# A change to a kernel

A Trainium2 kernel in raw Bass. Each change is traced through the code before it is run; then its result is given, and at the end why.

## The inputs

From the reference program:

~~~python
kernel_name = 'mk_gnn_resnorm_d2_gnn_r32_5162a4'
~~~

The reference program's inputs, by name, type and shape:

~~~text
x: float32 [50000, 128]
src: int32 [25000]
dst: int32 [25000]
edge_attr_128: float32 [25000, 128]
L0_gnn_Wl0: float32 [128, 128]
L0_gnn_bl0: float32 [128]
L0_gnn_Wr0: float32 [128, 128]
L0_gnn_Wl1: float32 [128, 128]
L0_gnn_bl1: float32 [128]
L0_gnn_Wr1: float32 [128, 128]
L0_gnn_Wl2: float32 [128, 128]
L0_gnn_bl2: float32 [128]
L0_gnn_Wr2: float32 [128, 128]
L1_gnn_Wq: float32 [128, 128]
L1_gnn_Wk: float32 [128, 128]
L1_gnn_Wv: float32 [128, 128]
L1_gnn_Wek: float32 [128, 128]
L1_gnn_Wev: float32 [128, 128]
L1_gnn_W_exp: float32 [8, 8]
L1_gnn_W_out: float32 [128, 128]
~~~

## The kernel

This version passes the check below. Parts that the changes do not touch are left out, as marked.

~~~python
from contextlib import ExitStack
import concourse.bass as bass
from concourse import mybir
F32 = mybir.dt.float32
I32 = mybir.dt.int32
BF16 = mybir.dt.bfloat16
ALU = mybir.AluOpType
ACT = mybir.ActivationFunctionType
P = 128
TPC = 4
CH = P * TPC
U = 8
LINE = 256
SORT = P * LINE
# ... lines 15 to 18 left out
class At:
    def __init__(self, phase, j, u, last=False, per=U):
        self.phase, self.j, self.u, self.last, self.per = phase, j, u, last, per
    def index(self):
        return self.j * self.per + self.u
    def slot(self, n):
        return self.u % n
    def use(self, n):
# ... lines 27 to 32 stand in the diff
        return At(self.phase, self.j, self.u // n, self.last, self.per // n)
class Signal:
    def __init__(self, semaphore, name, buffers, by, phases, credit=None):
# ... lines 36 to 41 left out
        for name, chunks in self.phases:
# ... lines 43 to 48 left out
    def of(self, c):
        return self.sems[c.slot(self.n)]
    def after(self, c, ago=0):
        assert ago % self.n == 0
        return (c.use(self.n) + (self._had(c.phase, c.slot(self.n), False) + 1 - ago // self.n + self.credit)) * self.by
    def free(self, c):
        return self.after(c, self.buffers)
    def earlier(self, eng, c, chunks):
        for slot in range(self.n):
            had = self._had(c.phase, slot, False) + -(-(chunks - 1 - slot) // self.n)
            eng.wait_ge(self.sems[slot], (had + self.credit) * self.by)
# ... lines 60 to 72 stand in the diff
        for u in range(U):
            for n, f in stages:
                f(At(phase, j, u + n))
    for s in range(whole * U, count):
        single(s)
def take(ap, start, n):
    return ap[start:start + n] if isinstance(start, int) else ap[bass.ds(start, n)]
def take_cols(ap, start, n):
    return ap[:, start:start + n] if isinstance(start, int) else ap[:, bass.ds(start, n)]
def by_tile(ap):
    return ap.rearrange("p (t d) -> p t d", t=TPC)
def gnn_kernel(nc, x, src, dst, ea, Wl0, bl0, Wr0, Wl1, bl1, Wr1, Wl2, bl2, Wr2,
               Wq, Wk, Wv, Wek, Wev, Wexp, Wout, out):
    N, D = x.shape
    E = src.shape[0]
    H = Wexp.shape[0]
# ... lines 89 to 99 stand in the diff
    eae = dram("edge_attr_with_dst", (E, XW))
    xp = dram("x_prime", (N, D))
    attended = dram("attended", (EP, D))
    prod_table = [dram(f"mean_product{i}", (EP + P, D)) for i in range(3)]
# ... lines 104 to 106 left out
    with ExitStack() as ctx:
# ... lines 108 to 111 left out
        bank = [ctx.enter_context(nc.psum_tensor(f"bank{i}", [P, CH], F32)) for i in range(8)]
        ident = sb("ident", [P, P])
# ... lines 114 to 116 left out
        wraw = sb("wraw", [P, 12, D])
        wt = sb("wt", [P, 9, D])
        wexp_rows = sb("wexp_rows", [P, H])
        wexp_rep = sb("wexp_rep", [P, H, HD])
        bcol = sb("bcol", [P, 2])
        b2 = sb("b2", [3, D])
        b2part = sb("b2part", [3, 3, D], BF16)
        b2rest = sb("b2rest", [3, 2, D])
        b2mask = sb("b2mask", [3, 3, D], BF16)
        b2row = sb("b2row", [3, TPC, D], BF16)
        ones3 = sb("ones3", [3, P], BF16)
        hsrc = sb("hsrc", [P, EP])
        carved = [0]
        def part(shape, dt=F32):
            n = 1
            for k in shape:
                n *= k
            ap = hsrc[:, carved[0]:carved[0] + n]
            carved[0] += n
            names = " ".join("abcd"[:len(shape)])
            if len(shape) > 1:
                ap = ap.rearrange(f"p ({names}) -> p {names}", **dict(zip("abcd", shape[:-1])))
            return ap if dt == F32 else ap.bitcast(dt)
# ... lines 140 to 150 left out
        value = part([8, LINE])
        carry_row = sb("carry_row", [1, 3, P + 1])
        carry_col = sb("carry_col", [P, 1])
        col_f = sb("col_f", [P, 2, LINE])
# ... lines 155 to 163 stand in the diff
        idx_c = sb("idx_c", [P, U, TPC], I32)
        idx_d = sb("idx_d", [P, U, TPC], I32)
        lval = sb("lval", [P, U, TPC])
        flag = sb("flag", [P, 4, CH])
        h0, h1, h2 = (sb(f"h{i}", [P, 2, CH]) for i in range(3))
        seg = sb("seg", [P, 2, CH])
        prod = sb("prod", [P, 4, TPC, D])
# ... lines 171 to 178 left out
        PL = part([U, 3, TPC, D])
        carved[0] = 0
        GP = part([U, TPC, D])
        GD = part([U, TPC, D])
# ... lines 183 to 195 left out
        (W_L0, W_R0, W_L1, W_R1, W_L2, W_R2, W_V, W_OUT, W_Q, W_K, W_EK, W_EV) = range(12)
        W_FILES = [Wl0, Wr0, Wl1, Wr1, Wl2, Wr2, Wv, Wout, Wq, Wk, Wek, Wev]
        T_L, T_R, T_V, T_VO, T_NOUT = (0, 2, 4), (1, 3, 5), 6, 7, 8
        V_SRC_A, V_DST_A, V_PUT_A, V_ID_B, V_SRC_B, V_PUT_B, V_POS, V_INV = range(8)
        go = sem("go")
        held = {e: sem(f"held_{e}") for e in ("sp", "pool", "dve")}
        pool_const = sem("pool_const")
        keys_loaded = sem("keys_loaded")
        w_loaded = sem("w_loaded")
        small_loaded = sem("small_loaded")
        dve_step = sem("dve_step")
        const_ready = sem("const_ready")
        w_turned = sem("w_turned")
        w_ready = sem("w_ready")
        vo_done = sem("vo_done")
# ... lines 211 to 221 left out
        all_out = sem("all_out")
        signals = []
# ... lines 224 to 230 stand in the diff
        MEANS = [(f"mean{i}", NC) for i in range(3)]
        CHAIN = [("dense", NN), ("dst", NC)]
        NODES = [("dense", NN), ("attend", NN)]
        NORM = [("dense", NN), ("dst", NC), ("attend", 3 * NC)]
# ... lines 235 to 241 left out
        m_h = signal("m_h", 2, 1, MEANS)
# ... lines 243 to 250 left out
        t_done, t_kept = signal("t_done", 2, 1, CHAIN), signal("t_kept", 2, 1, CHAIN)
        u1_done, u1_kept = signal("u1_done", 2, 1, CHAIN), signal("u1_kept", 2, 1, CHAIN)
        u2_done, u2_kept = signal("u2_done", 2, 1, CHAIN), signal("u2_kept", 2, 1, CHAIN)
        y_done = signal("y_done", 2, 1, NORM)
        added0 = signal("added0", 2, 1, DST)
        added = signal("added", 2, 1, NORM)
# ... lines 257 to 290 left out
        def wait_normed(eng, c):
            sig, what, _ = normed_by(c)
            eng.wait_ge(sig.of(what), sig.after(what))
        def wait_norm_slot(eng, c):
            sig, what, ago = normed_by(c)
            eng.wait_ge(sig.of(what), sig.after(what, ago))
        def hold(eng, name):
            eng.sem_inc(held[name], 1)
        def file_rows(table, rows, c):
            return take(table, rows - CH if c.last else c.index() * CH, CH).rearrange("(q t) d -> q t d", t=TPC)
        def sorted_rows(table, c):
# ... lines 302 to 307 stand in the diff
                plan.append(("turn", 0))
            for b in range(k - 1, -1, -1):
# ... lines 310 to 316 left out
        def _(sp):
# ... lines 318 to 324 left out
            for w, row in enumerate((dst, src)):
                sp.dma_start(kin[0:whole, w, :], row[0:whole * LINE].rearrange("(p f) -> p f", f=LINE)).then_inc(keys_loaded, 16)
                sp.dma_start(kin[whole:whole + 1, w, 0:E - whole * LINE], row[whole * LINE:E].rearrange("(a f) -> a f", a=1)).then_inc(keys_loaded, 16)
            for i, w in enumerate(W_FILES):
                sp.dma_start(wraw[:, i, :], w).then_inc(w_loaded, 16)
            for h in range(H):
                sp.dma_start(wexp_rows[HD * h:HD * (h + 1), :], Wexp[h:h + 1, :].to_broadcast([HD, H])).then_inc(small_loaded, 16)
            for i, b in enumerate((bl0, bl1)):
                sp.dma_start(bcol[:, i:i + 1], b.rearrange("(p a) -> p a", a=1)).then_inc(small_loaded, 16)
            sp.dma_start(b2[:, :], bl2.rearrange("(a n) -> a n", a=1).to_broadcast([3, D])).then_inc(small_loaded, 16)
            for i in range(2):
                sp.dma_start(prod_table[i][EP:EP + P, :], zrow[:, :]).then_inc(zero_out, 16)
# ... lines 337 to 357 stand in the diff
            sp.wait_ge(keys_out, 32)
            sp.wait_ge(zero_out, 16 * 6)
            for w in range(2):
                for side in range(2):
                    sp.dma_start(near[:, w, side, :], key_row[w][2 * side:2 * side + SORT].rearrange("(p f) -> p f", f=LINE)).then_inc(near_in, 16)
# ... lines 363 to 366 left out
            def x_load(c):
                sp.wait_ge(added.of(c), added.after(c, U))
                sp.dma_start(XN[:, c.slot(U), :, :], file_rows(x, N, c)).then_inc(x_in.of(c), 16)
            def x_store(c):
                if c.last:
# ... lines 372 to 378 stand in the diff
                sp.dma_start(flag[:, c.slot(4), :], on_all(reset_row if c.phase == "attend" else same_row, c)).then_inc(flag_in.of(c), 16)
            def prod_store(c):
# ... lines 381 to 388 stand in the diff
                hold(sp, "sp")
                sp.wait_ge(added.of(c), added.after(c, U))
                hold(sp, "sp")
# ... lines 392 to 395 left out
            def node_load(half):
                def f(c):
                    node, item = c.item(2, half), c.item(3, 2 * half)
                    sp.wait_ge(added.of(item), added.after(item, 3 * U // 2))
                    sp.dma_start(XN[:, node.slot(U), :, :], file_rows(xp, N, node)).then_inc(x_in.of(node), 16)
                return f
            def att_store(i):
                def f(c):
                    item = c.item(3, i)
                    if item.last:
                        x_out.earlier(sp, item, 3 * NC)
                    wait_normed(sp, item)
# ... lines 408 to 413 stand in the diff
            def rest_load(c):
                sp.wait_ge(put_free.of(c), put_free.after(c, U))
                hold(sp, "sp")
                sp.dma_start(XN[:, c.slot(U), :, :], sorted_rows(attended, c)).then_inc(x_in.of(c), 16)
# ... lines 418 to 421 left out
        def _(pool):
            pool.wait_ge(go, 1)
            pool.memset(ident[:, :], 0.0).then_inc(pool_const, 1)
            pool.wait_ge(pool_const, 1)
            pool.affine_select(out=ident[:, :], in_=ident[:, :], compare_op=ALU.not_equal, fill=1.0, base=0,
                               pattern=[[-1, P]], channel_multiplier=1).then_inc(pool_const, 1)
# ... lines 428 to 441 stand in the diff
                return f
            def gather(buf, table, idx, width, c, sig):
# ... lines 444 to 449 left out
            def lk_stage(c):
                pool.tensor_copy(lval[:, c.slot(4), :], take_cols(col_f[:, 0, :], c.index() * TPC, TPC))
                pool.tensor_copy(idx_a[:, c.slot(4), :], take_cols(col_i[:, V_PUT_A, :], c.index() * TPC, TPC)).then_inc(idx_ready.of(c), 1)
            def lk_put(c):
                pool.wait_ge(idx_ready.of(c), idx_ready.after(c))
                hold(pool, "pool")
                for t in range(TPC):
                    pool.indirect_dma_start(xe, bass.IndirectOffsetOnAxis(ap=idx_a[:, c.slot(4), t:t + 1], axis=0),
                                            lval[:, c.slot(4), t:t + 1], None, element_offset=D,
                                            bounds_check=N - 1, oob_is_err=False).then_inc(put_done.of(c), 16)
# ... lines 460 to 464 left out
            def mean_stage(c):
                pool.wait_ge(m_turned.of(c), m_turned.after(c, U))
                cols = col_i[:, V_SRC_A, :] if c.phase == "mean0" else lookup[:, :]
                pool.tensor_copy(idx_a[:, c.slot(U), :], take_cols(cols, c.index() * TPC, TPC)).then_inc(idx_ready.of(c), 1)
# ... lines 469 to 484 left out
            def dst_stage(c):
                pool.wait_ge(t_done.of(c), t_done.after(c, U))
                hold(pool, "pool")
                pool.tensor_copy(idx_a[:, c.slot(U), :], take_cols(col_i[:, V_DST_A, :], c.index() * TPC, TPC)).then_inc(idx_ready.of(c), 1)
            def dst_gather(c):
                pool.wait_ge(idx_ready.of(c), idx_ready.after(c))
                pool.wait_ge(added.of(c), added.after(c, U))
                hold(pool, "pool")
                gather(GX, x, idx_a, D, c, gathered)
            def put_stage(c):
                cols = col_i[:, V_PUT_A if c.phase == "dst" else V_PUT_B, :]
                pool.tensor_copy(idx_b[:, c.slot(U), :], take_cols(cols, c.index() * TPC, TPC)).then_inc(put_ready.of(c), 1)
            def put(c):
                pool.wait_ge(put_ready.of(c), put_ready.after(c))
                if c.phase == "dst":
                    pool.wait_ge(n_done.of(c), n_done.after(c))
                    table, rows = xp, normed[:, c.slot(4), :, :]
                else:
                    pool.wait_ge(x_in.of(c), x_in.after(c))
                    table, rows = out, XN[:, c.slot(U), :, :]
                hold(pool, "pool")
                for t in range(TPC):
                    pool.indirect_dma_start(table,
                                            bass.IndirectOffsetOnAxis(ap=idx_b[:, c.slot(U), t:t + 1], axis=0),
                                            rows[:, t, :], None,
                                            bounds_check=N - 1, oob_is_err=False).then_inc(put_done.of(c), 16)
            def settle(c):
                pool.wait_ge(put_done.of(c), put_done.after(c))
                hold(pool, "pool")
                pool.sem_inc(put_free.of(c), 1)
            m_turned.end(pool, "mean2")
# ... lines 516 to 522 stand in the diff
            def att_stage(c):
                rows_used(c)
                hold(pool, "pool")
                pool.tensor_copy(idx_c[:, c.slot(U), :], take_cols(col_i[:, V_SRC_B, :], c.index() * TPC, TPC))
                pool.tensor_copy(idx_a[:, c.slot(U), :], take_cols(col_i[:, V_ID_B, :], c.index() * TPC, TPC)).then_inc(idx_ready.of(c), 1)
            def att_gather(c):
# ... lines 529 to 531 left out
                pool.wait_ge(dst_idx.of(c), dst_idx.free(c))
                pool.wait_ge(added.of(item), added.after(item, 3 * U))
# ... lines 534 to 545 left out
            x_out.end(pool, "attend")
            run(pool, "rest", [(3, put_stage), (2, put), (0, settle)], NC)
            put_done.end(pool, "rest")
        @block.tensor
# ... lines 550 to 561 stand in the diff
                    steps += 1
                    side ^= what == "compare"
                    continue
                pe.wait_ge(sort_step, 2 * steps + 2)
                for i in range(4):
                    last = turn_in(bank[turns % 2][:, i * P:(i + 1) * P],
# ... lines 568 to 573 stand in the diff
            pe.wait_ge(carry_made, 2)
            turn_in(bank[4][:, 0:1], carry_row[0:1, 2, 0:P]).then_inc(carry_turned, 1)
            pe.wait_ge(value_ready, 1)
            for i in range(8):
                for a in range(2):
                    last = turn_in(bank[i][:, a * P:(a + 1) * P], value[:, i, a * P:(a + 1) * P])
# ... lines 580 to 588 stand in the diff
                    pe.wait_ge(gathered.of(c), gathered.after(c))
                    rows_turned(GX, c)
                else:
                    pe.wait_ge(x_in.of(c), x_in.after(c))
# ... lines 593 to 599 stand in the diff
                    pe.wait_ge(pl_in.of(c), pl_in.after(c))
                    for t in range(TPC):
                        last = pe.matmul(psum[:, t * P:(t + 1) * P], PL[:, c.slot(U), i, t, :], ident[:, :],
# ... lines 603 to 611 stand in the diff
                y = bank[6 + c.slot(2)]
                pe.matmul(y[:, :], ones3[:, :], b2row[:, :, :].rearrange("k t d -> k (t d)"), start=True, stop=False)
                for t in range(TPC):
                    last = pe.matmul(y[:, t * P:(t + 1) * P], h2[:, c.slot(2), t * P:(t + 1) * P], wt[:, T_R[2], :],
# ... lines 616 to 627 stand in the diff
                else:
                    i = int(c.phase[-1]) - 1
                    pe.matmul(psum[:, :], wt[:, T_R[i], :], take_cols(hsrc, c.index() * CH, CH), start=True, stop=False)
                    for t in range(TPC):
                        last = pe.matmul(psum[:, t * P:(t + 1) * P], GX[:, c.slot(U), t, 0:D], ident[:, :],
                                         start=False, stop=t == TPC - 1)
                last.then_inc(m_turned.of(c), 1)
            def mean_prod(c):
# ... lines 636 to 646 stand in the diff
            added.end(pe, "dst")
            def att_turn(i):
                rows, sig = ((GX, ea_got), (GP, gathered), (GD, dst_got))[i]
                def f(c):
                    item = c.item(3, i)
                    pe.wait_ge(sig.of(c), sig.after(c))
                    pe.wait_ge(a_kept.of(item), a_kept.free(item))
                    for t in range(TPC):
                        last = turn_in(bank[0][:, t * P:(t + 1) * P], rows[:, c.slot(U), t, 0:D])
                    last.then_inc(a_turned.of(item), 1)
                return f
            def node_turn(half):
                def f(c):
                    node = c.item(2, half)
                    pe.wait_ge(x_in.of(node), x_in.after(node))
                    pe.wait_ge(f_kept.of(node), f_kept.free(node))
                    for t in range(TPC):
                        last = turn_in(bank[1][:, t * P:(t + 1) * P], XN[:, node.slot(U), t, :])
                    last.then_inc(f_turned.of(node), 1)
                return f
            def att_qkv(c):
                s, kept = c.slot(2), c.item(3, 2)
                pe.wait_ge(a_kept.of(kept), a_kept.after(kept))
                pe.wait_ge(a_qk.of(c), a_qk.free(c))
                pe.matmul(bank[2][:, :], wraw[:, W_Q, :], src_t[:, c.slot(4), :], start=True, stop=True)
                pe.matmul(bank[3][:, :], wraw[:, W_K, :], h2[:, s, :], start=True, stop=False)
                pe.matmul(bank[3][:, :], wraw[:, W_EK, :], h0[:, s, :], start=False, stop=True).then_inc(a_qk_psum.of(c), 1)
                pe.wait_ge(a_v.of(c), a_v.free(c))
                pe.matmul(bank[4][:, :], wraw[:, W_V, :], h2[:, s, :], start=True, stop=False)
                pe.matmul(bank[4][:, :], wraw[:, W_EV, :], h0[:, s, :], start=False, stop=True).then_inc(a_v_psum.of(c), 1)
            def att_logit(c):
                pe.wait_ge(a_qk.of(c), a_qk.after(c))
                pe.wait_ge(a_dmax.of(c), a_dmax.free(c))
                pe.matmul(bank[5][:, :], wexp_rep[:, :, :].rearrange("p h d -> p (h d)"), qk[:, :],
                          start=True, stop=True).then_inc(a_logit.of(c), 1)
            def att_y(c):
# ... lines 683 to 685 left out
                pe.wait_ge(added.of(item), added.free(item))
# ... lines 687 to 690 left out
                last.then_inc(y_done.of(item), 1)
            def node_y(half):
                def f(c):
                    item, node = c.item(3, 2 * half), c.item(2, half)
                    pe.wait_ge(f_kept.of(node), f_kept.after(node))
                    pe.wait_ge(added.of(item), added.free(item))
                    for t in range(TPC):
                        last = pe.matmul(bank[6 + item.slot(2)][:, t * P:(t + 1) * P],
                                         node_t[:, node.slot(4), t * P:(t + 1) * P], wt[:, T_VO, :], start=True, stop=True)
                    last.then_inc(y_done.of(item), 1)
                return f
            run(pe, "attend", [(0, node_y(0)), (0, att_y), (0, node_y(1)), (2, att_qkv), (3, att_turn(0)), (1, node_turn(0)),
                               (3, att_turn(1)), (1, node_turn(1)), (3, att_turn(2)), (2, att_logit)], NC)
        @block.scalar
# ... lines 705 to 711 stand in the diff
            def xe_store(c):
                if c.last:
                    xe_out.earlier(act, c, NN)
                act.wait_ge(xe_in.of(c), xe_in.after(c))
                act.dma_start(file_rows(xe, N, c), XB[:, c.slot(4), :, :]).then_inc(xe_out.of(c), 16)
            run(act, "xe", [(2, xe_load), (0, xe_store)], NN)
            act.wait_ge(cols_ready, 1)
# ... lines 719 to 733 stand in the diff
                act.activation(logv[:, s, :], mv[:, s, :, 1], ACT.Ln, bias=eps[:, 0:1]).then_inc(n_log.of(c), 1)
                act.wait_ge(n_log.of(c), n_log.after(c))
# ... lines 736 to 755 stand in the diff
                def f(c):
                    item, y = c.item(3, i), c.item(3, 1)
                    act.wait_ge(a_turned.of(item), a_turned.after(item))
                    if i == 1:
                        act.wait_ge(y_done.of(y), y_done.after(y, 12))
                        to = src_t[:, c.slot(4), :]
                    else:
                        act.wait_ge(a_v_psum.of(c), a_v_psum.after(c, 2))
                        to = (h2 if i else h0)[:, c.slot(2), :]
                    act.activation(to, bank[0][:, :], ACT.Copy).then_inc(a_kept.of(item), 1)
                return f
            def node_keep(half):
                def f(c):
                    item, node = c.item(3, 2 * half), c.item(2, half)
                    act.wait_ge(f_turned.of(node), f_turned.after(node))
                    act.wait_ge(y_done.of(item), y_done.after(item, 6))
                    act.activation(node_t[:, node.slot(4), :], bank[1][:, :], ACT.Copy).then_inc(f_kept.of(node), 1)
                return f
            def att_k(c):
                act.wait_ge(a_qk_psum.of(c), a_qk_psum.after(c))
                act.wait_ge(a_qk.of(c), a_qk.free(c))
                act.activation(k_sb[:, :], bank[3][:, :], ACT.Copy).then_inc(a_k.of(c), 1)
            def att_v(c):
                act.wait_ge(a_v_psum.of(c), a_v_psum.after(c))
                act.wait_ge(a_wv.of(c), a_wv.after(c, 2))
                act.activation(v_sb[:, c.slot(2), :], bank[4][:, :], ACT.Copy).then_inc(a_v.of(c), 1)
# ... lines 782 to 794 left out
            def node_norm(half):
                def f(c):
                    item, node = c.item(3, 2 * half), c.item(2, half)
                    s = norm_slot(item)
                    act.wait_ge(n_shift.of(node), n_shift.after(node))
                    act.wait_ge(x_out.of(item), x_out.free(item))
                    for t in range(TPC):
                        last = act.activation(normed[:, item.slot(4), t, :], res[:, s, t, :], ACT.Identity,
                                              bias=shift[:, s, t:t + 1], scale=rstd[:, s, t:t + 1])
                    last.then_inc(n_node.of(node), 1)
# ... lines 805 to 809 left out
        def _(dve):
            done = [0]
            def link(ins):
                done[0] += 1
                ins.then_inc(dve_step, 1)
                dve.wait_ge(dve_step, done[0])
            dve.memset(kin[:, :, :], N).then_inc(pad_ready, 1)
            dve.memset(zrow[:, :], 0.0).then_inc(pad_ready, 1)
            link(dve.memset(ones[:, :], 1.0))
            link(dve.memset(ones3[:, :], 1.0))
# ... lines 820 to 848 stand in the diff
            link(dve.tensor_scalar(w[1], dst_k, -float(HALF), None, ALU.add))
            link(dve.tensor_scalar(w[2], w[0], -2.0, 1.0, ALU.mult, ALU.add))
            link(dve.tensor_tensor(w[1], w[1], w[2], ALU.mult))
# ... lines 852 to 912 left out
            link(dve.tensor_scalar(w[1], w[1], -float(SRC0), None, ALU.add))
            link(dve.tensor_scalar(w[4], vb, 0x7FFF, None, ALU.bitwise_and))
# ... lines 915 to 920 stand in the diff
            dve.tensor_scalar(resetf[:, :], resetf[:, :], RESET, None, ALU.mult).then_inc(flags_made, 1)
            for i, (to, v) in enumerate(((V_PUT_A, w[0]), (V_PUT_B, w[1]))):
# ... lines 923 to 926 left out
            dve.tensor_tensor_scan(local[:, 1, :], same[:, :], ones[:, :], 1.0, ALU.mult, ALU.mult).then_inc(carry_made, 1)
# ... lines 928 to 930 left out
            dve.tensor_tensor_scan(carry_row[0:1, 2, 1:P + 1], carry_row[0:1, 1, 0:P], carry_row[0:1, 0, 0:P], 0.0,
                                   ALU.mult, ALU.add).then_inc(carry_made, 1)
# ... lines 933 to 942 left out
            def add(rows, c):
                s = norm_slot(c)
                y = by_tile(bank[6 + c.slot(2)][:, :])
                dve.wait_ge(y_done.of(c), y_done.after(c))
                wait_norm_slot(dve, c)
                if c.phase == "dst":
                    dve.tensor_tensor(res[:, s, :, :], y, rows, ALU.add).then_inc(added0.of(c), 1)
                    dve.wait_ge(added0.of(c), added0.after(c))
                    dve.wait_ge(pl_in.of(c), pl_in.after(c))
                    dve.tensor_tensor(res[:, s, :, :], res[:, s, :, :], PL[:, c.slot(U), 2, :, :], ALU.add).then_inc(added.of(c), 1)
                else:
                    dve.tensor_tensor(res[:, s, :, :], y, rows, ALU.add).then_inc(added.of(c), 1)
                dve.wait_ge(added.of(c), added.after(c))
# ... lines 956 to 963 left out
            def norm(c):
                s, (sig, what, _) = norm_slot(c), normed_by(c)
                dve.wait_ge(n_rstd.of(c), n_rstd.after(c))
                if c.phase == "dst":
                    dve.wait_ge(put_free.of(c), put_free.free(c))
                else:
                    dve.wait_ge(x_out.of(c), x_out.free(c))
                for t in range(TPC):
                    last = dve.tensor_scalar(normed[:, c.slot(4), t, :], res[:, s, t, :], mv[:, s, t, 0:1],
                                             rstd[:, s, t:t + 1], ALU.subtract, ALU.mult)
                last.then_inc(sig.of(what), 1)
            def add_x(c):
# ... lines 976 to 982 stand in the diff
                dve.wait_ge(m_prod.of(c), m_prod.free(c))
                before = c.before()
                dve.wait_ge(m_seg.of(before), m_seg.after(before))
                dve.tensor_tensor_scan(seg[:, c.slot(2), :], flag[:, c.slot(4), :], take_cols(hsrc, c.index() * CH, CH),
                                       seg[:, before.slot(2), CH - 1:CH], ALU.mult, ALU.add).then_inc(m_seg.of(c), 1)
                if c.phase == "mean0":
                    dve.wait_ge(gathered.of(c), gathered.after(c))
                    dve.tensor_copy(take_cols(lookup, c.index() * TPC, TPC), GX[:, c.slot(U), :, D:D + 1].rearrange("p t a -> p (t a)"))\
                       .then_inc(m_look.of(c), 1)
            def mean_scale(c):
# ... lines 993 to 1002 stand in the diff
            for sums in (runmax, den, num):
                link(dve.memset(sums[:, :, :], 0.0))
            def att_qk(c):
                dve.wait_ge(a_k.of(c), a_k.after(c))
                dve.wait_ge(a_logit.of(c), a_logit.free(c))
                dve.tensor_tensor(qk[:, :], bank[2][:, :], k_sb[:, :], ALU.mult).then_inc(a_qk.of(c), 1)
            def att_max(c):
# ... lines 1010 to 1013 left out
                dve.tensor_copy(runmax[:, s, 0:1], runmax[:, before.slot(2), CH:CH + 1]).then_inc(a_carry.of(c), 1)
# ... lines 1015 to 1017 left out
                dve.tensor_tensor_scan(top, reset, logit, runmax[:, s, 0:1], ALU.add, ALU.max).then_inc(a_max.of(c), 1)
                dve.wait_ge(a_exp.of(c), a_exp.free(c))
                dve.wait_ge(a_max.of(c), a_max.after(c))
                dve.tensor_tensor(dmax[:, 0, :], prev, reset, ALU.add).then_inc(a_step1.of(c), 1)
                dve.tensor_tensor(dmax[:, 1, :], logit, top, ALU.subtract)
                dve.wait_ge(a_step1.of(c), a_step1.after(c))
                dve.tensor_tensor(dmax[:, 0, :], dmax[:, 0, :], top, ALU.subtract).then_inc(a_dmax.of(c), 1)
            def att_sums(c):
# ... lines 1026 to 1028 left out
                dve.tensor_tensor_scan(den[:, s, :], decay[:, :], weight[:, :], den[:, before.slot(2), CH - 1:CH],
                                       ALU.mult, ALU.add).then_inc(a_den.of(c), 1)
# ... lines 1031 to 1041 left out
            def att_add(i):
                def f(c):
                    rows = GP[:, c.slot(U), :, :] if i == 1 else XN[:, c.item(2, i // 2).slot(U), :, :]
                    add(rows, c.item(3, i))
# ... lines 1046 to 1049 left out
                def f(c):
                    item, node = c.item(3, 2 * half), c.item(2, half)
                    s = norm_slot(item)
                    dve.wait_ge(n_rstd.of(item), n_rstd.after(item))
                    dve.scalar_tensor_tensor(shift[:, s, :], mv[:, s, :, 0], -1.0, rstd[:, s, :], ALU.mult, ALU.mult)\
                       .then_inc(n_shift.of(node), 1)
# ... lines 1056 to 1077 left out
~~~

## The check

Each version is built for the chip and then run in the instruction-level simulator with its race detector on. The run must end, and the outputs must be finite and agree with the reference within bounds. A version can fail by a data race, a semaphore race, a deadlock, NaN or inf, wrong values, a read of memory that it has not written, or a refusal by the build. The simulator fills memory that was never written with NaN and refuses most reads of bytes that still belong to an earlier tile.

## Change 1, to the kernel above

~~~diff
--- before.py
+++ after.py
@@ -27,6 +27,8 @@
         return self.j * (self.per // n) + self.u // n
     def before(self):
         return At(self.phase, self.j, self.u - 1)
+    def later(self, phase, chunks):
+        return At(phase, self.j, self.u + chunks, self.last)
     def item(self, n, i):
         return At(self.phase, self.j, self.u * n + i, self.last and i == n - 1, self.per * n)
     def chunk(self, n):
@@ -60,13 +62,13 @@
     def end(self, eng, phase):
         for slot in range(self.n):
             eng.wait_ge(self.sems[slot], (self._had(phase, slot, True) + self.credit) * self.by)
-def run(eng, phase, stages, count):
+def run(eng, phase, stages, count, to_end=True):
     lead = max(n for n, _ in stages)
     whole = (count - 1 - lead) // U
     def single(s):
         for n, f in stages:
             if 0 <= s + n < count:
-                f(At(phase, (s + n) // U, (s + n) % U, s + n == count - 1))
+                f(At(phase, (s + n) // U, (s + n) % U, to_end and s + n == count - 1))
     for s in range(-lead, 0):
         single(s)
     with eng.Fori(0, whole) as j:
@@ -89,11 +91,12 @@
     HD = D // H
     NC = -(-E // CH)
     NN = -(-N // CH)
+    FIRST = NN - NC
     EP = NC * CH
     XW = D + 4
     HALF = N // 2
     MAG0, SRC0 = 128, 512
-    assert D == P and N <= 50432 and E < 1 << 15 and EP <= SORT
+    assert D == P and N <= 50432 and E < 1 << 15 and EP <= SORT and NN == 2 * NC
     def dram(name, shape, dt=F32):
         return nc.dram_tensor(name, shape, dt, kind="Internal").ap()
     xe = dram("x_with_lookup", (N, XW))
@@ -155,9 +158,9 @@
         col_i = sb("col_i", [P, 6, LINE], I32)
         lookup = sb("lookup", [P, LINE], I32)
         XB = part([4, TPC, XW])
-        EB = part([4, TPC, XW])
         dsti = sb("dsti", [P, 4, TPC], I32)
         XN = sb("XN", [P, U, TPC, D])
+        EB = XN[:, :, :, :].rearrange("p s t d -> p (s t d)")[:, 0:4 * TPC * XW].rearrange("p (s t d) -> p s t d", s=4, t=TPC)
         GX = sb("GX", [P, U, TPC, XW])
         idx_a = sb("idx_a", [P, U, TPC], I32)
         idx_b = sb("idx_b", [P, U, TPC], I32)
@@ -224,7 +227,7 @@
         def signal(name, buffers, by, phases, credit=None):
             signals.append(Signal(sem, name, buffers, by, phases, credit))
             return signals[-1]
-        XE, EA, LK = [("xe", NN)], [("ea", NC)], [("lk", NC)]
+        XE, EA, LK = [("xe", NN)], [("mean1", NC)], [("lk", NC)]
         xe_in, xe_out = signal("xe_in", 4, 16, XE), signal("xe_out", 4, 16, XE)
         ea_in, ea_out = signal("ea_in", 4, 32, EA), signal("ea_out", 4, 16, EA)
         ea_dst = signal("ea_dst", 4, 1, EA)
@@ -302,6 +305,8 @@
             return take(table, c.index() * CH, CH).rearrange("(t q) d -> q t d", q=P)
         def on_all(row, c):
             return take(row, c.index() * CH, CH).rearrange("(a n) -> a n", a=1).to_broadcast([P, CH])
+        def second(f):
+            return lambda c: f(c.later("dense", FIRST))
         plan = []
         for k in range(1, LOGN + 1):
             if k > 8:
@@ -337,21 +342,6 @@
             for w in range(2):
                 for at in (0, SORT + 1):
                     sp.dma_start(key_row[w][at:at + 1].rearrange("(a n) -> a n", a=1), zrow[0:1, 0:1]).then_inc(zero_out, 16)
-            def ea_load(c):
-                s = c.slot(4)
-                sp.wait_ge(ea_out.of(c), ea_out.free(c))
-                hold(sp, "sp")
-                sp.dma_start(EB[:, s, :, 0:D], file_rows(ea, E, c)).then_inc(ea_in.of(c), 16)
-                sp.dma_start(dsti[:, s, :], take(dst, E - CH if c.last else c.index() * CH, CH).rearrange("(q t) -> q t", t=TPC)).then_inc(ea_in.of(c), 16)
-            def ea_store(c):
-                if c.last:
-                    ea_out.earlier(sp, c, NC)
-                sp.wait_ge(ea_in.of(c), ea_in.after(c))
-                hold(sp, "sp")
-                sp.wait_ge(ea_dst.of(c), ea_dst.after(c))
-                hold(sp, "sp")
-                sp.dma_start(file_rows(eae, E, c), EB[:, c.slot(4), :, :]).then_inc(ea_out.of(c), 16)
-            run(sp, "ea", [(2, ea_load), (0, ea_store)], NC)
             sp.wait_ge(keys_made, 1)
             for w in range(2):
                 sp.dma_start(key_row[w][1:SORT + 1].rearrange("(p f) -> p f", f=LINE), keyf[:, w, :]).then_inc(keys_out, 16)
@@ -372,7 +362,7 @@
                     x_out.earlier(sp, c, NN)
                 sp.wait_ge(n_done.of(c), n_done.after(c))
                 sp.dma_start(file_rows(xp, N, c), normed[:, c.slot(4), :, :]).then_inc(x_out.of(c), 16)
-            run(sp, "dense", [(7, x_load), (0, x_store)], NN)
+            run(sp, "dense", [(7, x_load), (0, x_store)], FIRST, to_end=False)
             def flag_load(c):
                 sig = m_seg if c.phase != "attend" else a_step1
                 sp.wait_ge(sig.of(c), sig.after(c, 4))
@@ -381,8 +371,24 @@
                 sp.wait_ge(m_scaled.of(c), m_scaled.after(c))
                 hold(sp, "sp")
                 sp.dma_start(sorted_rows(prod_table[int(c.phase[-1])], c), prod[:, c.slot(4), :, :]).then_inc(m_stored.of(c), 16)
-            for i in range(3):
-                run(sp, f"mean{i}", [(3, flag_load), (0, prod_store)], NC)
+            def ea_load(c):
+                s = c.slot(4)
+                sp.wait_ge(ea_out.of(c), ea_out.free(c))
+                hold(sp, "sp")
+                sp.dma_start(EB[:, s, :, 0:D], file_rows(ea, E, c)).then_inc(ea_in.of(c), 16)
+                sp.dma_start(dsti[:, s, :], take(dst, E - CH if c.last else c.index() * CH, CH).rearrange("(q t) -> q t", t=TPC)).then_inc(ea_in.of(c), 16)
+            def ea_store(c):
+                if c.last:
+                    ea_out.earlier(sp, c, NC)
+                sp.wait_ge(ea_in.of(c), ea_in.after(c))
+                hold(sp, "sp")
+                sp.wait_ge(ea_dst.of(c), ea_dst.after(c))
+                hold(sp, "sp")
+                sp.dma_start(file_rows(eae, E, c), EB[:, c.slot(4), :, :]).then_inc(ea_out.of(c), 16)
+            run(sp, "mean0", [(3, flag_load), (7, second(x_load)), (0, prod_store), (0, second(x_store))], NC)
+            added.end(sp, "dense")
+            run(sp, "mean1", [(3, flag_load), (2, ea_load), (0, prod_store), (0, ea_store)], NC)
+            run(sp, "mean2", [(3, flag_load), (0, prod_store)], NC)
             m_stored.end(sp, "mean2")
             def pl_load(c):
                 sp.wait_ge(u2_done.of(c), u2_done.after(c, U))
@@ -408,6 +414,7 @@
                     to = sorted_rows(attended, c) if i == 1 else file_rows(out, N, c.item(2, i // 2))
                     sp.dma_start(to, normed[:, item.slot(4), :, :]).then_inc(x_out.of(item), 16)
                 return f
+            ea_out.end(sp, "mean1")
             run(sp, "attend", [(3, flag_load), (2, node_load(0)), (2, node_load(1)), (0, att_store(0)),
                                (0, att_store(1)), (0, att_store(2))], NC)
             x_out.end(sp, "attend")
@@ -428,14 +435,7 @@
             pool.iota(pos[:, :], pattern=[[1, LINE]], base=0, channel_multiplier=LINE).then_inc(pool_const, 1)
             for s in range(4):
                 pool.memset(XB[:, s, :, D:XW], float(EP)).then_inc(pool_const, 1)
-                pool.memset(EB[:, s, :, D:XW], 0.0).then_inc(pool_const, 1)
-            pool.wait_ge(pool_const, 11)
-            def ea_fill(c):
-                s = c.slot(4)
-                pool.wait_ge(ea_in.of(c), ea_in.after(c))
-                hold(pool, "pool")
-                pool.tensor_copy(EB[:, s, :, D:D + 1], dsti[:, s, :].rearrange("p (t a) -> p t a", a=1)).then_inc(ea_dst.of(c), 1)
-            run(pool, "ea", [(0, ea_fill)], NC)
+            pool.wait_ge(pool_const, 7)
             def stage(ap, signal_, buf):
                 def f(c):
                     pool.tensor_copy(buf[:, c.slot(U), :], take_cols(ap, c.index() * TPC, TPC)).then_inc(signal_.of(c), 1)
@@ -516,7 +516,7 @@
             x_out.end(pool, "dense")
             run(pool, "dst", [(8, dst_stage), (7, dst_gather), (2, put_stage), (1, put), (0, settle)], NC)
             put_done.end(pool, "dst")
-            ea_out.end(pool, "ea")
+            ea_out.end(pool, "mean1")
             def rows_used(c):
                 item = c.item(3, 2)
                 pool.wait_ge(a_turned.of(item), a_turned.after(item, 3 * U))
@@ -550,12 +550,10 @@
         def _(pe):
             def turn_in(dst, src):
                 return pe.transpose(dst, src, ident[0:src.shape[0], 0:src.shape[0]])
-            pe.wait_ge(pool_const, 11)
+            pe.wait_ge(pool_const, 7)
             pe.wait_ge(w_loaded, 16 * len(W_FILES))
             for i in range(7):
                 turn_in(bank[2 + i // 4][:, i % 4 * P:(i % 4 + 1) * P], wraw[:, i, :]).then_inc(w_turned, 1)
-            pe.wait_ge(w_ready, 1)
-            pe.matmul(bank[4][:, 0:D], wt[:, T_V, :], wraw[:, W_OUT, :], start=True, stop=True).then_inc(vo_done, 1)
             steps = turns = side = 0
             for what, _ in plan:
                 if what != "turn":
@@ -568,6 +566,8 @@
                                    V[side][:, :, :].rearrange("p w f -> p (w f)")[:, i * P:(i + 1) * P])
                 last.then_inc(turned, 1)
                 turns += 1
+            pe.wait_ge(w_ready, 1)
+            pe.matmul(bank[4][:, 0:D], wt[:, T_V, :], wraw[:, W_OUT, :], start=True, stop=True).then_inc(vo_done, 1)
             pe.wait_ge(carry_made, 1)
             for i in range(2):
                 turn_in(bank[2 + i][0:1, 0:P], local[:, i, LINE - 1:LINE]).then_inc(carry_turned, 1)
@@ -580,9 +580,9 @@
                 last.then_inc(value_turned, 1)
             pe.wait_ge(cols_ready, 1)
             def rows_turned(rows, c):
-                pe.wait_ge(t_kept.of(c), t_kept.free(c))
+                pe.wait_ge(t_kept.of(c), t_kept.after(c, 1))
                 for t in range(TPC):
-                    last = turn_in(bank[c.slot(2)][:, t * P:(t + 1) * P], rows[:, c.slot(U), t, 0:D])
+                    last = turn_in(bank[0][:, t * P:(t + 1) * P], rows[:, c.slot(U), t, 0:D])
                 last.then_inc(t_done.of(c), 1)
             def chain_t(c):
                 if c.phase == "dst":
@@ -593,7 +593,7 @@
                     rows_turned(XN, c)
             def layer(i, c, psum, before, kept_before, done, kept):
                 pe.wait_ge(kept_before.of(c), kept_before.after(c))
-                pe.wait_ge(kept.of(c), kept.free(c))
+                pe.wait_ge(kept.of(c), kept.after(c, 1))
                 dst_phase = c.phase == "dst"
                 last = pe.matmul(psum[:, :], wt[:, T_R[i], :], before[:, c.slot(2), :], start=True, stop=not dst_phase)
                 if dst_phase:
@@ -603,9 +603,9 @@
                                          start=False, stop=t == TPC - 1)
                 last.then_inc(done.of(c), 1)
             def chain_1(c):
-                layer(0, c, bank[2 + c.slot(2)], h0, t_kept, u1_done, u1_kept)
+                layer(0, c, bank[1], h0, t_kept, u1_done, u1_kept)
             def chain_2(c):
-                layer(1, c, bank[4 + c.slot(2)], h1, u1_kept, u2_done, u2_kept)
+                layer(1, c, bank[2], h1, u1_kept, u2_done, u2_kept)
             def chain_y(c):
                 pe.wait_ge(u2_kept.of(c), u2_kept.after(c))
                 pe.wait_ge(added.of(c), added.free(c))
@@ -616,12 +616,11 @@
                                      start=False, stop=t == TPC - 1)
                 last.then_inc(y_done.of(c), 1)
             chain = [(3, chain_t), (2, chain_1), (1, chain_2), (0, chain_y)]
-            run(pe, "dense", chain, NN)
-            added.end(pe, "dense")
+            run(pe, "dense", chain, FIRST, to_end=False)
             def mean_turn(c):
                 pe.wait_ge(gathered.of(c), gathered.after(c))
-                pe.wait_ge(m_h.of(c), m_h.free(c))
-                psum = bank[c.slot(2)]
+                pe.wait_ge(m_h.of(c), m_h.after(c, 1))
+                psum = bank[5]
                 if c.phase == "mean0":
                     for t in range(TPC):
                         last = turn_in(psum[:, t * P:(t + 1) * P], GX[:, c.slot(U), t, 0:D])
@@ -636,11 +635,12 @@
                 pe.wait_ge(m_seg.of(c), m_seg.after(c))
                 pe.wait_ge(m_scaled.of(c), m_scaled.free(c))
                 for t in range(TPC):
-                    last = pe.matmul(bank[2 + c.slot(2)][:, t * P:(t + 1) * P], seg[:, c.slot(2), t * P:(t + 1) * P],
+                    last = pe.matmul(bank[3 + c.slot(2)][:, t * P:(t + 1) * P], seg[:, c.slot(2), t * P:(t + 1) * P],
                                      wt[:, T_L[int(c.phase[-1])], :], start=True, stop=True)
                 last.then_inc(m_prod.of(c), 1)
+            beside = [(lead, second(f)) for lead, f in chain]
             for i in range(3):
-                run(pe, f"mean{i}", [(1, mean_turn), (0, mean_prod)], NC)
+                run(pe, f"mean{i}", [(1, mean_turn), (0, mean_prod)] + (beside if i == 0 else []), NC)
                 m_h.end(pe, f"mean{i}")
             m_scaled.end(pe, "mean2")
             run(pe, "dst", chain, NC)
@@ -705,7 +705,7 @@
         def _(act):
             act.preload_act_table_set("natural_log_exp_and_others")
             act.wait_ge(go, 1)
-            act.wait_ge(pool_const, 11)
+            act.wait_ge(pool_const, 7)
             def xe_load(c):
                 act.wait_ge(xe_out.of(c), xe_out.free(c))
                 act.dma_start(XB[:, c.slot(4), :, 0:D], file_rows(x, N, c)).then_inc(xe_in.of(c), 16)
@@ -719,15 +719,15 @@
             def keep_t(c):
                 act.wait_ge(t_done.of(c), t_done.after(c))
                 act.wait_ge(u1_done.of(c), u1_done.free(c))
-                act.activation(h0[:, c.slot(2), :], bank[c.slot(2)][:, :], ACT.Copy).then_inc(t_kept.of(c), 1)
+                act.activation(h0[:, c.slot(2), :], bank[0][:, :], ACT.Copy).then_inc(t_kept.of(c), 1)
             def keep_1(c):
                 act.wait_ge(u1_done.of(c), u1_done.after(c))
                 act.wait_ge(u2_done.of(c), u2_done.free(c))
-                act.activation(h1[:, c.slot(2), :], bank[2 + c.slot(2)][:, :], ACT.Relu, bias=bcol[:, 0:1]).then_inc(u1_kept.of(c), 1)
+                act.activation(h1[:, c.slot(2), :], bank[1][:, :], ACT.Relu, bias=bcol[:, 0:1]).then_inc(u1_kept.of(c), 1)
             def keep_2(c):
                 act.wait_ge(u2_done.of(c), u2_done.after(c))
                 act.wait_ge(y_done.of(c), y_done.free(c))
-                act.activation(h2[:, c.slot(2), :], bank[4 + c.slot(2)][:, :], ACT.Relu, bias=bcol[:, 1:2]).then_inc(u2_kept.of(c), 1)
+                act.activation(h2[:, c.slot(2), :], bank[2][:, :], ACT.Relu, bias=bcol[:, 1:2]).then_inc(u2_kept.of(c), 1)
             def inverse_root(c):
                 s = norm_slot(c)
                 act.wait_ge(n_aggr.of(c), n_aggr.after(c))
@@ -736,20 +736,25 @@
                 wait_norm_slot(act, c)
                 act.activation(rstd[:, s, :], logv[:, s, :], ACT.Exp, scale=-0.5).then_inc(n_rstd.of(c), 1)
             chain = [(3, keep_t), (2, keep_1), (1, keep_2), (0, inverse_root)]
-            run(act, "dense", chain, NN)
+            run(act, "dense", chain, FIRST, to_end=False)
+            def ea_fill(c):
+                s = c.slot(4)
+                act.wait_ge(ea_in.of(c), ea_in.after(c))
+                act.activation(EB[:, s, :, D:XW], dsti[:, s, :].rearrange("p (t a) -> p t a", a=1).to_broadcast([P, TPC, XW - D]),
+                               ACT.Copy).then_inc(ea_dst.of(c), 1)
             def mean_keep(c):
                 act.wait_ge(m_turned.of(c), m_turned.after(c))
                 i = int(c.phase[-1])
                 h = take_cols(hsrc, c.index() * CH, CH)
                 if i == 0:
-                    act.activation(h, bank[c.slot(2)][:, :], ACT.Copy).then_inc(m_h.of(c), 1)
+                    act.activation(h, bank[5][:, :], ACT.Copy).then_inc(m_h.of(c), 1)
                 else:
-                    act.activation(h, bank[c.slot(2)][:, :], ACT.Relu, bias=bcol[:, i - 1:i]).then_inc(m_h.of(c), 1)
+                    act.activation(h, bank[5][:, :], ACT.Relu, bias=bcol[:, i - 1:i]).then_inc(m_h.of(c), 1)
             for i in range(3):
                 if i:
                     m_seg.end(act, f"mean{i - 1}")
-                run(act, f"mean{i}", [(0, mean_keep)], NC)
-            y_done.end(act, "dense")
+                beside = [[(lead, second(f)) for lead, f in chain], [(1, ea_fill)], []][i]
+                run(act, f"mean{i}", [(0, mean_keep)] + beside, NC)
             run(act, "dst", chain, NC)
             y_done.end(act, "dst")
             def att_keep(i):
@@ -820,29 +825,9 @@
             link(dve.memset(eps[:, :], EPS))
             link(dve.memset(carry_row[:, :, :], 0.0))
             link(dve.memset(seg[:, :, :], 0.0))
-            dve.wait_ge(w_turned, 7)
-            link(dve.tensor_copy(wt[:, 0:4, :], by_tile(bank[2][:, :])))
-            dve.tensor_copy(wt[:, 4:7, :], bank[3][:, 0:3 * P].rearrange("p (t d) -> p t d", t=3)).then_inc(w_ready, 1)
-            dve.wait_ge(w_ready, 1)
-            dve.wait_ge(vo_done, 1)
-            link(dve.tensor_copy(wt[:, T_VO, :], bank[4][:, 0:D]))
-            link(dve.tensor_scalar(wt[:, T_NOUT, :], wraw[:, W_OUT, :], -1.0, None, ALU.mult))
-            dve.wait_ge(small_loaded, 16 * (H + 3))
-            link(dve.tensor_scalar(wexp_rep[:, :, :], wexp_rows[:, :].rearrange("p (h a) -> p h a", a=1).to_broadcast([P, H, HD]),
-                                   float(HD) ** -0.5, None, ALU.mult))
-            link(dve.tensor_copy(b2part[:, 0, :], b2[:, :]))
-            link(dve.tensor_tensor(b2rest[:, 0, :], b2[:, :], b2part[:, 0, :], ALU.subtract))
-            link(dve.tensor_copy(b2part[:, 1, :], b2rest[:, 0, :]))
-            link(dve.tensor_tensor(b2rest[:, 1, :], b2rest[:, 0, :], b2part[:, 1, :], ALU.subtract))
-            link(dve.tensor_copy(b2part[:, 2, :], b2rest[:, 1, :]))
-            for i in range(3):
-                link(dve.tensor_scalar(b2mask[:, i, :], b2part[:, i, :], ident[0:3, i:i + 1], None, ALU.mult))
-            link(dve.tensor_tensor(b2mask[:, 0, :], b2mask[:, 0, :], b2mask[:, 1, :], ALU.add))
-            link(dve.tensor_tensor(b2mask[:, 0, :], b2mask[:, 0, :], b2mask[:, 2, :], ALU.add))
-            for t in range(TPC):
-                link(dve.tensor_copy(b2row[:, t, :], b2mask[:, 0, :]))
             w = [one[:, :] for one in work]
             a_bits, b_bits = V[0][:, 0, :].bitcast(I32), V[0][:, 1, :].bitcast(I32)
+            dve.wait_ge(pool_const, 7)
             dve.wait_ge(keys_loaded, 64)
             dst_k, src_k = kin[:, 0, :], kin[:, 1, :]
             link(dve.tensor_scalar(w[0], dst_k, float(HALF), None, ALU.is_lt))
@@ -915,6 +900,27 @@
             for to, v, most in ((V_SRC_A, w[3], N - 1), (V_DST_A, w[0], N - 1), (V_ID_B, w[4], E - 1), (V_SRC_B, w[1], N - 1)):
                 link(dve.tensor_scalar(value[:, to, :], v, float(most), None, ALU.min))
             link(dve.tensor_copy(value[:, V_POS, :], pos[:, :]))
+            dve.wait_ge(w_turned, 7)
+            link(dve.tensor_copy(wt[:, 0:4, :], by_tile(bank[2][:, :])))
+            dve.tensor_copy(wt[:, 4:7, :], bank[3][:, 0:3 * P].rearrange("p (t d) -> p t d", t=3)).then_inc(w_ready, 1)
+            dve.wait_ge(w_ready, 1)
+            dve.wait_ge(vo_done, 1)
+            link(dve.tensor_copy(wt[:, T_VO, :], bank[4][:, 0:D]))
+            link(dve.tensor_scalar(wt[:, T_NOUT, :], wraw[:, W_OUT, :], -1.0, None, ALU.mult))
+            dve.wait_ge(small_loaded, 16 * (H + 3))
+            link(dve.tensor_scalar(wexp_rep[:, :, :], wexp_rows[:, :].rearrange("p (h a) -> p h a", a=1).to_broadcast([P, H, HD]),
+                                   float(HD) ** -0.5, None, ALU.mult))
+            link(dve.tensor_copy(b2part[:, 0, :], b2[:, :]))
+            link(dve.tensor_tensor(b2rest[:, 0, :], b2[:, :], b2part[:, 0, :], ALU.subtract))
+            link(dve.tensor_copy(b2part[:, 1, :], b2rest[:, 0, :]))
+            link(dve.tensor_tensor(b2rest[:, 1, :], b2rest[:, 0, :], b2part[:, 1, :], ALU.subtract))
+            link(dve.tensor_copy(b2part[:, 2, :], b2rest[:, 1, :]))
+            for i in range(3):
+                link(dve.tensor_scalar(b2mask[:, i, :], b2part[:, i, :], ident[0:3, i:i + 1], None, ALU.mult))
+            link(dve.tensor_tensor(b2mask[:, 0, :], b2mask[:, 0, :], b2mask[:, 1, :], ALU.add))
+            link(dve.tensor_tensor(b2mask[:, 0, :], b2mask[:, 0, :], b2mask[:, 2, :], ALU.add))
+            for t in range(TPC):
+                link(dve.tensor_copy(b2row[:, t, :], b2mask[:, 0, :]))
             dve.wait_ge(near_in, 64)
             link(dve.tensor_tensor(same[:, :], keyf[:, 0, :], near[:, 0, 0, :], ALU.is_equal))
             link(dve.tensor_tensor(resetf[:, :], keyf[:, 1, :], near[:, 1, 0, :], ALU.not_equal))
@@ -976,7 +982,7 @@
                 add(XN[:, c.slot(U), :, :], c)
             def add_gathered(c):
                 add(GX[:, c.slot(U), :, 0:D], c)
-            run(dve, "dense", [(1, add_x), (0, norm)], NN)
+            run(dve, "dense", [(1, add_x), (0, norm)], FIRST, to_end=False)
             def mean_seg(c):
                 dve.wait_ge(m_h.of(c), m_h.after(c))
                 dve.wait_ge(flag_in.of(c), flag_in.after(c))
@@ -993,10 +999,11 @@
                 dve.wait_ge(m_prod.of(c), m_prod.after(c))
                 dve.wait_ge(m_stored.of(c), m_stored.free(c))
                 inv = take_cols(col_f[:, 1, :], c.index() * TPC, TPC).rearrange("p (t a) -> p t a", a=1).to_broadcast([P, TPC, D])
-                dve.tensor_tensor(prod[:, c.slot(4), :, :], by_tile(bank[2 + c.slot(2)][:, :]), inv, ALU.mult)\
+                dve.tensor_tensor(prod[:, c.slot(4), :, :], by_tile(bank[3 + c.slot(2)][:, :]), inv, ALU.mult)\
                    .then_inc(m_scaled.of(c), 1)
             for i in range(3):
-                run(dve, f"mean{i}", [(1, mean_seg), (0, mean_scale)], NC)
+                beside = [(1, second(add_x)), (0, second(norm))]
+                run(dve, f"mean{i}", [(1, mean_seg), (0, mean_scale)] + (beside if i == 0 else []), NC)
             x_out.end(dve, "dense")
             run(dve, "dst", [(1, add_gathered), (0, norm)], NC)
             put_done.end(dve, "dst")
~~~

### Trace

1. Hunks in order.
- `later(phase, chunks)` is new. `run` gains `to_end`. `FIRST = NN - NC`, with an assert `NN == 2 * NC`.
- `EB` leaves `hsrc` and becomes a view of `XN`. The ea signals are renamed to phase "mean1". `second` is new.
- SP: the ea loop moves into mean1. Dense runs `FIRST` chunks, the rest go beside mean0, and `added.end(sp, "dense")` and `ea_out.end(sp, "mean1")` are added.
- Pool: the EB memsets and `ea_fill` go, and `pool_const` is awaited at 7.
- PE: `vo_done` matmul after the sort turns. Chain banks become 0, 1, 2, the mean turn bank 5, products banks 3 and 4. Single banks wait `after(c, 1)`. `added.end(pe, "dense")` goes.
- ACT: the same banks, `ea_fill` in mean1, `y_done.end(act, "dense")` gone.
- DVE: the weight block moves behind the sort, with a `pool_const` wait. Half of dense runs beside mean0.

2. Indices. Under the asserts take NN = 98, NC = 49, FIRST = 49. The first run gives 0..48 with `last` False. `second` maps 0..48 to 49..97, and its last carries `last` True. In the loop `later` gives u + 49 with j unchanged, so index = 8j + u + 49. The slot (u + 49) % n is right because n divides 8, and `use` = j·(8/n) + (u + 49)//n continues the count. For c = 49 with n = 8: slot 1, use 6, and chunks 1, 9, ..., 41 precede it, which is six. `x_store` of 97 runs `x_out.earlier(sp, c, NN)`, so the overlapping last DRAM rows stay ordered.

3. Does `after(c, 1)` break `assert ago % self.n == 0`? `n` is set in lines 36 to 41, which are left out. It passes only if signals stepped by an engine use one semaphore. Every other printed `ago` is even (2, 4, 6, 8, 12, 24), so nothing printed decides it. Engine increments arrive in order and need no split, whereas DMA completions can arrive out of order, so n = 1 for `by` = 1 is plausible. This stays an open risk.

4. PSUM in mean0. The chain writes banks 0, 1, 2 and 6/7, the turn bank 5, the products 3/4. These are disjoint, so the removed `added.end(pe, "dense")` guarded nothing now shared. Bank 0: the PE write of chunk c waits for `t_kept` of c - 1, which is ACT's read of the same bank. Banks 1 and 2 wait on `u1_kept` and `u2_kept` likewise, and bank 5 on `m_h`. For banks 3/4 at mean0 to mean1 with NC odd, chunk 48 and the next chunk 0 both use slot 0. `mean_prod(0)` waits `m_seg` of mean1, which DVE issues behind `mean_scale(48)`. Whether that scan waits for the copy's end is not needed if `m_scaled.free` counts per slot. With one count it covers only chunk 47, so DVE's in-order queue is leant on; ScalarE/VectorE queues are strict FIFO in the Trainium skill's PSUM page, and a scan's own completion increment follows the earlier one. The change alters only the bank numbers here.

5. Deadlock in mean0? At trip s, PE does `mean_turn(s+1)`, `mean_prod(s)`, `chain_t(s+3)`, `chain_1(s+2)`, `chain_2(s+1)`, `chain_y(s)`. ACT does `mean_keep(s)`, `keep_t(s+3)`, `keep_1(s+2)`, `keep_2(s+1)`, `inverse_root(s)`. DVE does `mean_seg(s+1)`, `mean_scale(s)`, `add_x(s+1)`, `norm(s)`.
- PE s needs m_h(s), at the head of ACT s. ACT s-1 must be finished: its t, u1, u2 inputs come from PE s-1, and its last stage needs n_aggr(s-1) from DVE s-2, which needs y_done(s-1) from PE s-1. That is met.
- `mean_prod(s)` needs m_seg(s), the head of DVE s-1, behind `norm(s-2)`, which needs ACT s-2. Met.
- DVE's `add_x(s+1)` needs y_done(s+1) from PE s+1, which needs m_seg(s+1), already issued in this DVE trip, and m_h(s+1) from ACT s+1, whose predecessor needs DVE s-1. Met.
- ACT's `keep_t(s+3)` needs PE s, which needs only m_h(s) and DVE s-1. Met.

6. SP in mean0: `flag_load(s+3)` needs m_seg(s-1), `x_load(s+7)` needs added(s-1), `prod_store(s)` needs m_scaled(s), `x_store(s)` needs n_done(s). PE's `chain_t(s+3)` takes x_in from SP s-4, and DVE's flag s+1 from SP s-2. First trip s = -7: chunk 49 waits for added(41). Last trip s = 48: stores 97. There is no cycle.

7. EB over XN. The size is 4·4·132 = 2112 of 4096 elements. Can a load hit live XN rows? SP passes `added.end(sp, "dense")` first. `added` follows `y_done`, which follows the PE turns, and the final DVE read is its own. The next XN writer is `node_load`, behind `ea_out.end(sp, "mean1")`. The dst phase reads GX and PL. Closed.

8. The ea pipeline in mean1. SP s loads s+2 and stores s, and ACT s fills s+1. `ea_fill(s+1)` needs the load of SP s-1. `ea_store(s)` needs the fill of ACT s-1. SP s-1 needs only m_seg(s-2) and m_scaled(s-1). No cycle at the head either: the s = -1 trip fills 0, loaded at s = -2. A slot refill waits `ea_out.free`, so neither dsti nor the D:XW columns are overwritten early. Columns D:XW are all written by ACT before the store, and the DMA writes 0:D, so the dropped zero memset leaves no NaN. The int32 values lie under 2^24, exact in fp32. An int32 source with step 0 into SBUF breaks no operand rule the Trainium skill states for ScalarE.

9. `pool_const`: memset 1, select 1, iota 1, four XB memsets, total 7. DVE now waits 7 before using `pos` and `ident`, replacing the cover that `w_turned` gave.

10. The moved weights. Banks 2 and 3 hold the weight turns during the sort, whose turns use `bank[turns % 2]`, 0 and 1. PE then waits `w_ready`, raised by the copy of bank 3 behind a linked copy of bank 2, before the carry turns reuse banks 2 and 3. Bank 4 is read by a linked copy before `carry_made`, so the carry turn of bank 4 follows. DVE waits `vo_done` while PE has only `w_ready` ahead, its sort turns having been consumed. `small_loaded` is still met on DVE before `cols_ready`, so bcol on ACT is covered.

11. Dense to dst after `y_done.end(act, "dense")` goes. dst chunk 0 uses slot 0. Dense 96 was slot 0 and 97 slot 1, NN being even by the assert. `u1_done.free`, `y_done.free` and `added.free` reach back two, to 96: the right owner. The assert excludes an odd NN.

12. hsrc. `mean_keep` overwrites it during the second half of dense. Printed dense operands include XN, h0..h2, `res`, `normed`, `mv`, `logv` and `rstd`; the last five are declared in left-out lines. PL, GP and GD belong to later phases. In dst `take_cols(hsrc...)` is no longer read, so a `normed` carved there is not fully excluded.

13. Weighing: no printed line gives a fault. The open points are the value of `n` under `after(c, 1)` (a build refusal if it is 2) and the unseen buffers. The riskiest new access is `ea_load` into XN, closed by `added.end(sp, "dense")`. The forecast is a pass.

Verdict before the run: it passes the check (chance of passing: 82 in 100).

### Result

The version passed the check.

## Why change 1 passed

A near version failed with a data race:

~~~text
RaceCondition: Single-core race (core 0)
READ(hsrc) without proper synchronization with prior op WRITE(hsrc) which is Pool instruction #8, but this READ is only synchronized with Pool instructions through #4.
Prior Instruction I-2313 :  PL Iota out=[dt.int32@hsrc_set+512:[[25088, 128], [1, 256]]] pattern=[[1, 256]] base=0 channel_multiplier=256  update:S[pool_const]++1
Current Instruction I-13009 : DVE TensorTensor wait:S[dve_step]>=16 out=[dt.int32@hsrc_set+2560:[[25088, 128], [1, 256]]] in=[dt.int32@hsrc_set+4096:[[25088, 128], [1, 256]], dt.int32@hsrc_set+512:[[25088, 128], [1, 256]]] op=AluOpType.bitwise_or  update:S[dve_step]++1
~~~

From that version to this one:

~~~diff
--- before.py
+++ after.py
@@ -828,4 +828,5 @@
             w = [one[:, :] for one in work]
             a_bits, b_bits = V[0][:, 0, :].bitcast(I32), V[0][:, 1, :].bitcast(I32)
+            dve.wait_ge(pool_const, 7)
             dve.wait_ge(keys_loaded, 64)
             dst_k, src_k = kin[:, 0, :], kin[:, 1, :]
~~~

The easiest break is the moved weight block. On the vector queue it began with `dve.wait_ge(w_turned, 7)`, and the tensor engine raises `w_turned` only after its own `pool_const` wait (11 before this change). That wait therefore also ordered every later vector read behind Pool's `pool.iota(pos[:, :], ...)`. The change puts the block behind the sort, so the key packing ahead of it loses that cover. `dve.wait_ge(pool_const, 7)`, placed before the keys are read, restores it. Seven is the full count: ident memset, select, iota and four `XB` memsets.

The near version lacks only that line. Its message names the pair: the Iota I-2313, which updates `pool_const`, and the vector `bitwise_or` I-13009, which reads the same 256 int32 columns at `hsrc_set+512`. The read was ordered with Pool only through #4, while the Iota is #8. The printed code does not show the `bitwise_or`, but the Iota's pattern is that of `pos`. The rule comes from the message, and the Trainium skill's overview agrees: engines run in parallel and meet only through semaphores. `keys_loaded` counts DMAs and says nothing of the Iota.

The `ident` read in `b2mask` stays behind `w_turned` in both versions.

On a chip. No chip run of this version is shown, and a pass in the simulator leaves that open.

The trace in hindsight. The forecast was right. Step 9 decided it: it counts 7 and names `w_turned` as the lost cover, though only in brief, while step 13 ranks `ea_load` as riskier.

Step 5 is false in "needs only m_h(s) and DVE s-1": `chain_t(s+3)` also waits `x_in` and the previous `t_kept`, and `mean_turn(s+1)` waits `gathered`. Step 8 is false in "SP s-1 needs only m_seg(s-2) and m_scaled(s-1)": its `ea_store(s-1)` also waits `ea_in` and `ea_dst`, the latter from ACT s-2. No cycle follows from either.

The pass settles step 3: `n` is 1 for the signals given `after(c, 1)`. Steps 3 and 12 rested on left-out lines; step 12 is settled only as far as the race detector sees.

To carry over. When a block that begins with a semaphore wait is moved later on an engine's queue, list what that wait ordered through other engines, and check that each read now ahead of it still follows a wait that covers its producer.
